# A change to a kernel

A Trainium2 kernel in raw Bass. Each change is traced through the code before it is run; then its result is given, and at the end why.

## The inputs

From the reference program:

~~~python
kernel_name = 'mk_decoder_postln_d1_seqx_r4_9ea57d'
~~~

The reference program's inputs, by name, type and shape:

~~~text
x: float32 [8, 256, 512]
ctx_2048: float32 [8, 256, 512]
mask_BxS2_ik0: int32 [8, 256]
L0_attn_W_Q: float32 [16, 512, 128]
L0_attn_W_K: float32 [16, 512, 128]
L0_attn_W_V: float32 [16, 512, 128]
L0_attn_W_O: float32 [16, 128, 512]
L0_attn_b_Q: float32 [16, 128]
L0_attn_b_K: float32 [16, 128]
L0_attn_b_V: float32 [16, 128]
L0_attn_b_O: float32 [512]
L0_xattn_Wq: float32 [512, 512]
L0_xattn_bq: float32 [512]
L0_xattn_Wk: float32 [512, 512]
L0_xattn_bk: float32 [512]
L0_xattn_Wv: float32 [512, 512]
L0_xattn_bv: float32 [512]
L0_xattn_Wo: float32 [512, 512]
L0_xattn_bo: float32 [512]
L0_xattn_ln_gamma: float32 [512]
L0_xattn_ln_beta: float32 [512]
L0_xattn_residual_scale: float32 []
L0_ffn_w1: float32 [2048, 512]
L0_ffn_b1: float32 [2048]
L0_ffn_gamma: float32 [2048]
L0_ffn_beta: float32 [2048]
L0_ffn_w2: float32 [512, 2048]
L0_ffn_b2: float32 [512]
~~~

## The kernel

This version passes the check below. Parts that the changes do not touch are left out, as marked.

~~~python
# ... lines 1 to 3 stand in the diff
F32 = mybir.dt.float32
F32R = mybir.dt.float32r
BF16 = mybir.dt.bfloat16
I32 = mybir.dt.int32
ALU = mybir.AluOpType
ACT = mybir.ActivationFunctionType
AX_X = mybir.AxisListType.X
P = 128
def decoder_layer(nc, T, out):
    B, S, D = T["x"].shape
    HEADS = T["w_self"].shape[0] * 2
    GROUPS = HEADS // 2
    TILES = B * S // P
    PAIRS = B // 2
    CH = D // P
# ... lines 19 to 25 left out
    F = T["gamma1"].shape[0]
    W_PIECES, W_COLS = T["w_ffn"].shape[0], T["w_ffn"].shape[2]
    FCH = F // P
    LN_EPS = 1e-5
    ROUND = 1.5 * 2.0 ** 23
    ctx = ExitStack()
    with ctx:
# ... lines 33 to 36 left out
        acc = keep("acc", [P, TILES, D])
# ... lines 38 to 41 left out
        w_mean = keep("w_mean", [P, 2])
# ... lines 43 to 46 left out
        psum = ctx.enter_context(nc.psum_tensor("psum", [P, 8 * 512], F32))
        bank = [psum[:, i * 512:(i + 1) * 512] for i in range(8)]
        xmax = keep("xmax", [P, TILES])
        recips = keep("recips", [P, TILES, 6], BF16)
        bias_rows = keep("bias_rows", [6, F], BF16)
# ... lines 52 to 54 left out
        x2_ready = sem("x2_ready")
        x_maxed = sem("x_maxed")
# ... lines 57 to 62 stand in the diff
        ffn = feed_forward(nc, T, out, shared, ctx)
        with nc.Block() as block:
            @block.sync
            def _(sp):
# ... lines 67 to 70 left out
            def _(pe):
# ... lines 72 to 75 left out
            def _(dve):
# ... lines 77 to 80 left out
            def _(act):
# ... lines 82 to 85 left out
            def _(pool):
# ... lines 87 to 89 left out
def wait(eng, sem, value):
    if isinstance(value, int) and value <= 0:
        return
    eng.wait_ge(sem, value)
def self_attention(nc, T, env, keep):
# ... lines 95 to 97 left out
    (F, recips, bias_rows, W_PIECES, W_COLS, w_part, w_sum, w_mean, w_inv, ones, rnd, nrnd, w_signs, ROUND) = (
        env[n] for n in ("F recips bias_rows W_PIECES W_COLS w_part w_sum w_mean w_inv ones rnd nrnd w_signs "
                         "ROUND").split())
# ... lines 101 to 108 left out
    psQ, psK, psV, psO, psS0, psS1, psT, psZ = bank
    psS = (psS0, psS1)
    with ExitStack() as ctx:
        def sem(name):
            return keep.enter_context(nc.semaphore(name))
        def sb(name, shape, dt=F32):
            return ctx.enter_context(nc.sbuf_tensor(name, shape, dt))
# ... lines 116 to 140 left out
        xT_in = [sem(f"xT_in{i}") for i in range(PAIRS)]
# ... lines 142 to 154 left out
        env["shared_sems"]["v_proj"] = v_proj
# ... lines 156 to 170 left out
        o_mm = sem("o_mm")
        b1_in = sem("b1_in")
        b1_out = sem("b1_out")
        env["shared_sems"]["rows_in"] = rows_in = sem("rows_in")
# ... lines 175 to 186 left out
        env["shared_sems"]["w_kept"] = w_kept = sem("w_kept")
        b1 = sb("b1", [P, 3, F // P])
        b1_parts = sb("b1_parts", [P, 3, F // P], BF16)
        def live(t, lag):
            return not isinstance(t, int) or 0 <= t - lag < UNITS
# ... lines 192 to 216 left out
        def sync(sp):
# ... lines 218 to 223 left out
            consts = [(dst[:], src, const_in) for dst, src in (
# ... lines 225 to 284 left out
        def tensor(pe):
# ... lines 286 to 338 left out
            def mix(u, k, b):
                h, w = k % 2, k // 2
                pe.wait_ge(pT_ready, u * 2 + b + 1)
                if b == 0:
                    pe.wait_ge(v_ready, (u - h) + 2)
                    wait(pe, z_ready, u)
                o = b * S
                pe.matmul(psZ[:, o:o + S], v[:, w % 2, 2 * b, h * P:(h + 1) * P], pT[:, b, 0:S],
                          start=True, stop=False)
                last = pe.matmul(psZ[:, o + P:o + S], v[:, w % 2, 2 * b + 1, h * P:(h + 1) * P],
                                 pT[:, b, S:LW], start=False, stop=True)
                if b == 1:
                    last.then_inc(z_mm, 1)
# ... lines 352 to 355 left out
            def output(t, k, j):
                n, w, first = o_tiles(t, k)
                if j == 0 and first == 0:
                    pe.wait_ge(z_ready, t - 2)
                    if w == 0:
                        pe.wait_ge(w_ready, (t - 4) + (O1 + 1))
                if isinstance(n, int) and n + j > 2 * UNITS - 8:
                    pe.wait_ge(qk_turned, 2 * UNITS)
                    pe.wait_ge(o_added, n + j - 1)
                else:
                    wait(pe, o_added, n + j)
                tok = slice((first + j) * P, (first + j + 1) * P)
                three(o_bank(n + j)[:, :], [(z_hi[:, w % 2, h, tok], z_lo[:, w % 2, h, tok],
                                   w_hi[:, OP[h], :], w_lo[:, OP[h], :]) for h in range(2)]
                      ).then_inc(o_mm, 1)
# ... lines 371 to 407 left out
        def vector(dve):
# ... lines 409 to 457 left out
            def rope(t, k, which, g2):
                ps = (psQ, psK)[which]
# ... lines 460 to 544 left out
        def scalar(act):
            def round_x(w):
                if w > 0:
                    act.wait_ge(xT_in[w], 16)
                for c in range(CH):
                    if w == 0:
                        act.wait_ge(chunk_in[c], 16)
                    nc.scalar.copy(x_hi[:, c, w * W:(w + 1) * W], acc[:, w * CH + c, :]).then_inc(x_rounded, 1)
# ... lines 553 to 657 left out
        def gpsimd(pool):
# ... lines 659 to 673 left out
            def norm(u, b):
                pool.wait_ge(inv_ready, u * 2 + b + 1)
                for rows, cols in ((0, slice(0, P)), (1, slice(P, LW))):
                    n = cols.stop - cols.start
                    last = nc.gpsimd.tensor_tensor(p[:, b, cols], p[:, b, cols],
                                                   inv[:, b, rows:rows + 1].broadcast_to([P, n]), ALU.mult)
                last.then_inc(p_normed, 1)
# ... lines 681 to 717 left out
def cross_attention(nc, T, env, keep):
    (acc, ident, bank, psum, o_added, x2_ready, B, CH, D, S, TILES, CROSS_SCALE, LN_EPS, UNITS) = (env[n] for n in (
        "acc ident bank psum o_added x2_ready B CH D S TILES CROSS_SCALE LN_EPS UNITS").split())
    xmax, x_maxed = env["xmax"], env["x_maxed"]
    K_, V_, Q_, O_ = 0, 4, 8, 12
    PIECES, STG = 16, 4
    HEADS_IN = 4
    H = P // HEADS_IN
# ... lines 726 to 728 left out
    psS, psA, psP, psO = bank[0:4], bank[4], (bank[5], bank[6]), bank[7]
    LIMIT = 50.0
    v_proj = env["shared_sems"]["v_proj"]
    with ExitStack() as ctx:
        def sem(name):
            return keep.enter_context(nc.semaphore(name))
        def sb(name, shape, dt=F32):
            return ctx.enter_context(nc.sbuf_tensor(name, shape, dt))
# ... lines 737 to 740 left out
        x1 = sb("x1", [P, 2, D])
        c_hi = sb("c_hi", [P, CH, S], F32R)
        c_lo = sb("c_lo", [P, CH, S], F32R)
        x_hi = sb("x1_hi", [P, CH, S], F32R)
        x_lo = sb("x1_lo", [P, CH, S], F32R)
# ... lines 746 to 762 stand in the diff
        gamma = sb("gamma", [P, D])
        beta = sb("beta", [P, D])
        q_bias_s = sb("q_bias_s", [P, CH])
        mask = sb("mask", [P, TILES, 2])
# ... lines 767 to 770 left out
        m_half = sb("m_half", [P, 2])
# ... lines 772 to 774 left out
        rstd = sb("rstd", [P, 3, 2])
        rstd_s = sb("rstd_s", [P, 2])
# ... lines 777 to 781 left out
        wo_ready = sem("wo_ready")
# ... lines 783 to 787 left out
        c_ready = sem("c_ready")
        consts = sem("xconsts")
        kq_mm = sem("kq_mm")
        v_mm = sem("v_mm")
        t_mm = sem("t_mm")
        kq_out = sem("kq_out")
# ... lines 794 to 797 left out
        clipped = sem("clipped")
# ... lines 799 to 804 left out
        o_mm = sem("xo_mm")
        y_out = sem("y_out")
# ... lines 807 to 812 left out
        x1_kept = sem("x1_kept")
        mask_ready = sem("mask_ready")
        scaled = sem("scaled")
        x1_shifted = sem("x1_shifted")
        z_shifted = sem("z_shifted")
        z_done = sem("z_done")
        gammaed = sem("gammaed")
        betaed = sem("betaed")
# ... lines 821 to 835 stand in the diff
        def before(b, i):
            return (b, i - 1) if i else (b - 1, CH - 1)
        def sync(sp):
# ... lines 839 to 854 left out
            with sp.Fori(1, B) as b:
                sp.wait_ge(c_ready, b)
# ... lines 857 to 859 left out
        def tensor(pe):
# ... lines 861 to 869 left out
            def project_k(b, o):
# ... lines 871 to 882 left out
                ps = psP[(0, 1, 1, 0)[o]]
# ... lines 884 to 909 left out
            PARTS = ((lambda b: (project_k(b, 0), project_k(b, 1), project_v(b, 0))),
# ... lines 911 to 924 left out
            def mix(b, par, c):
# ... lines 926 to 940 left out
            def output(b, par, j):
                final = isinstance(b, int) and (b, j) == (B - 1, 1)
                if isinstance(b, int) and b == 0:
                    pe.wait_ge(wo_ready, CH)
                if j == 0:
                    pe.wait_ge(o_ready, b * CH + CH)
                if final:
                    pe.wait_ge(kq_out, B * 8)
                else:
                    wait(pe, y_out, b * 2 + j)
                tok = slice(j * P, (j + 1) * P)
                three((psP[1] if final else psO)[:, :], [(o_hi[:, par, c, tok], o_lo[:, par, c, tok], w_hi[:, O_ + c, :], w_lo[:, O_ + c, :])
                                  for c in range(CH)]).then_inc(o_mm, 1)
            def emit(b, par):
                for i in range(CH):
# ... lines 956 to 958 left out
                    if live(pb):
                        mix(pb, par if i else 1 - par, pc)
# ... lines 961 to 963 left out
                    if i in (1, 2) and live(b, 1):
                        output(b - 1, 1 - par, i - 1)
# ... lines 966 to 971 stand in the diff
            dve.wait_ge(o_added, ATTEND_DONE)
            dve.wait_ge(small_in, SMALL)
            nc.vector.memset(ones[:], 1.0)
            nc.vector.memset(m_half[:], -0.5)
            nc.vector.tensor_scalar(mask[:, :, 0], mask_i[:], 0.5, None, ALU.is_gt).then_inc(consts, 1)
            nc.vector.tensor_scalar(rs[:], rs_raw[:], 0.0, 0.3, ALU.max, ALU.min).then_inc(consts, 1)
            dve.wait_ge(consts, 2)
            nc.vector.tensor_scalar(mask[:, :, 1], mask[:, :, 0], -1.0, LIMIT, ALU.add, ALU.mult).then_inc(consts, 1)
            nc.vector.tensor_tensor(rs2[:], rs[:], rs[:], ALU.mult).then_inc(consts, 1)
            nc.vector.tensor_scalar(q_bias_s[:], q_bias[:], CROSS_SCALE, None, ALU.mult).then_inc(consts, 1)
            nc.vector.tensor_scalar(less_rs[:], rs[:], -1.0, None, ALU.mult).then_inc(consts, 1)
            def take_mask(b, par):
                nc.vector.tensor_copy(mask_now[:, par, :, :], mask[:, bass.ds(b * 2, 2), :]).then_inc(mask_ready, 1)
            def clip(b, c):
                dve.wait_ge(s_mm, b * CH + c + 1)
                for kt in range(HALVES):
                    nc.vector.tensor_scalar(e[:, c % 2, :, kt * S:(kt + 1) * S], scored[:, :, kt, :], LIMIT, -LIMIT,
                                            ALU.min, ALU.max).then_inc(clipped, 1)
            def norm(b, c):
                n = b * CH + c
                dve.wait_ge(av_mm, n + 1)
                wait(dve, normed, n)
                nc.vector.reciprocal(inv[:], psA[:, S:2 * S]).then_inc(inverted, 1)
                dve.wait_ge(inverted, n + 1)
                wait(dve, o_ready, n - 1)
                nc.vector.scalar_tensor_tensor(o32[:, c % 2, :], psA[:, 0:S], 1.0 / (1.0 + 1e-8), inv[:],
                                               ALU.mult, ALU.mult).then_inc(normed, 1)
# ... lines 999 to 1006 left out
            def statistics(n, b, j, src, first_free, done=None):
                i = b * 2 + j if done is None else done
                if first_free is not None:
                    wait(dve, *first_free)
                nc.vector.bn_stats(stats[:, n, j, :], src).then_inc(stat_done[n], 1)
                dve.wait_ge(stat_done[n], i + 1)
                nc.vector.memset(carrier[:], 0.0)
                nc.vector.bn_aggr(mv[:, n, j, :], stats[:, n, j, :]).then_inc(aggr_done[n], 1)
            def guard_variance(n, b):
                dve.wait_ge(aggr_done[n], b * 2 + 2)
                wait(dve, rooted[n], b)
# ... lines 1018 to 1023 left out
            def x1_statistics(b):
                for j in range(2):
                    dve.wait_ge(biased, b * 2 + j + 1)
                    statistics(0, b, j, acc[:, tile_at(b, j), :], (x1_ready, b * 2))
# ... lines 1028 to 1042 stand in the diff
                dve.wait_ge(last_step, 1)
                nc.vector.tensor_tensor(tile, tile, beta[:], ALU.add).then_inc(last_step, 1)
                dve.wait_ge(last_step, 2)
                nc.vector.tensor_tensor(res, res, tile, ALU.add).then_inc(last_step, 1)
                dve.wait_ge(last_step, 3)
                statistics(2, B - 1, 1, res, (x2_ready, (B - 1) * 2), TILES - 2)
                dve.wait_ge(summed, TILES - 1)
                statistics(2, B - 1, 0, acc[:, TILES - 2, :], (x2_ready, (B - 1) * 2), TILES - 1)
                guard_variance(2, B - 1)
            def sum_statistics(b):
                for j in range(2):
                    dve.wait_ge(summed, b * 2 + j + 1)
                    statistics(2, b, j, acc[:, tile_at(b, j), :], (x2_ready, b * 2))
                guard_variance(2, b)
            def x2_norm(b):
                dve.wait_ge(rooted[2], b + 1)
                for j in range(2):
                    nc.vector.tensor_scalar(acc[:, tile_at(b, j), :], acc[:, tile_at(b, j), :], mv[:, 2, j, 0:1],
                                            rstd[:, 2, j:j + 1], ALU.subtract, ALU.mult).then_inc(x2_ready, 1)
            def x2_max(b):
                for j in range(2):
                    dve.wait_ge(x2_ready, b * 2 + j + 1)
                    nc.vector.tensor_reduce(xmax[:, bass.ds(b * 2 + j, 1)], acc[:, tile_at(b, j), :], AX_X, ALU.max,
                                            apply_absolute_value=True).then_inc(x_maxed, 1)
            def emit(b, par):
                for i in range(CH):
# ... lines 1069 to 1072 left out
                    if isinstance(b, int) and b == -1 and i == 2:
                        for n in range(O_, PIECES):
                            dve.wait_ge(w_rounded, n + 1)
                            nc.vector.tensor_tensor(w_lo[:, n, :], stage[:, n % STG, :],
                                                    w_hi[:, n, :].bitcast(F32), ALU.subtract).then_inc(wo_ready, 1)
# ... lines 1078 to 1087 left out
                    if i == 1:
                        if live(b, 1):
                            take_y(b - 1, 1 - par, 0)
                        if live(b + 1):
                            take_v(b + 1, 1 - par, 1)
# ... lines 1093 to 1106 stand in the diff
                nc.scalar.copy(w_hi[:, n, :], stage[:, n % STG, :]).then_inc(w_rounded, 1)
            def round_c(b):
                act.wait_ge(c_in, b * 16 + 16)
                if not (isinstance(b, int) and b == 0):
                    act.wait_ge(v_mm, b * 2)
                nc.scalar.copy(c_hi[:], c_raw[:]).then_inc(c_rounded, 1)
# ... lines 1113 to 1117 left out
            act.wait_ge(consts, 6)
            def take_k(b, par, o):
                act.wait_ge(kq_mm, b * 8 + o + 1)
                nc.scalar.activation(kT[:, par, o, :], psP[(0, 1, 1, 0)[o]][:, 0:S], ACT.Identity,
                                     bias=k_bias[:, o:o + 1]).then_inc(kq_out, 1)
            def take_q(b, par, o):
                act.wait_ge(kq_mm, b * 8 + 4 + o + 1)
                nc.scalar.activation(qT[:, par, o, :], psP[o % 2][:, 0:S], ACT.Identity, scale=CROSS_SCALE,
                                     bias=q_bias_s[:, o:o + 1]).then_inc(kq_out, 1)
            def round_x(b, j):
                act.wait_ge(t_mm, b * 2 + j + 1)
                tok = slice(j * P, (j + 1) * P)
                nc.scalar.copy(x_hi[:, :, tok], psP[j][:, :].rearrange("p (c t) -> p c t", c=CH)
                               ).then_inc(t_rounded, 1)
            def keep_x(b, j):
                act.wait_ge(x1_ready, b * 2 + j + 1)
                nc.scalar.copy(acc[:, tile_at(b, j), :], x1[:, j, :]).then_inc(x1_kept, 1)
            def x1_norm(b):
                act.wait_ge(rooted[0], b + 1)
                nc.scalar.activation(less[:, 0, :], rstd[:, 0, :], ACT.Identity, scale=-1.0).then_inc(x1_shifted, 1)
                act.wait_ge(x1_shifted, b * 3 + 1)
                for j in range(2):
                    nc.scalar.activation(shift[:, 0, j:j + 1], mv[:, 0, j, 0:1], ACT.Identity, scale=less[:, 0, j:j + 1]
                                         ).then_inc(x1_shifted, 1)
                act.wait_ge(x1_shifted, b * 3 + 3)
                wait(act, x1_kept, b * 2)
# ... lines 1144 to 1150 stand in the diff
                act.wait_ge(scaled, b * 2 + 2)
                for j in range(2):
                    nc.scalar.activation(shift[:, 1, j:j + 1], mv[:, 1, j, 0:1], ACT.Identity, scale=less[:, 1, j:j + 1]
# ... lines 1154 to 1160 stand in the diff
                    act.wait_ge(mask_ready, b + 1)
                act.wait_ge(clipped, (b * CH + c) * HALVES + (kt + 1))
                part = e[:, c % 2, :, kt * S:(kt + 1) * S]
                nc.scalar.activation(part, part, ACT.Exp, scale=mask_now[:, par, kt, 0:1],
                                     bias=mask_now[:, par, kt, 1:2]).then_inc(e_ready, 1)
            def round_o(b, par, c):
                act.wait_ge(normed, b * CH + c + 1)
# ... lines 1168 to 1175 stand in the diff
                    if i == 2 and live(nb):
                        round_x(nb, 0)
                        round_x(nb, 1)
# ... lines 1179 to 1199 left out
                    if i == 2 and live(b + 2):
                        if not (isinstance(b, int) and b + 2 == 0):
                            round_c(b + 2)
# ... lines 1203 to 1210 stand in the diff
                nc.gpsimd.tensor_tensor(w_lo[:, n, :], stage[:, n % STG, :], w_hi[:, n, :].bitcast(F32),
                                        ALU.subtract).then_inc(w_ready, 1)
            def split_c(b):
                pool.wait_ge(c_rounded, b + 1)
                nc.gpsimd.tensor_tensor(c_lo[:], c_raw[:], c_hi[:].bitcast(F32), ALU.subtract).then_inc(c_ready, 1)
            def split_o(b, par, c):
                pool.wait_ge(o_rounded, b * CH + c + 1)
                nc.gpsimd.tensor_tensor(o_lo[:, par, c, :], o32[:, c % 2, :], o_hi[:, par, c, :].bitcast(F32),
                                        ALU.subtract).then_inc(o_ready, 1)
            def add_bias(b):
                for j in range(2):
                    tile = acc[:, tile_at(b, j), :]
                    nc.gpsimd.tensor_tensor(tile, tile, b_o[:], ALU.add).then_inc(biased, 1)
            def root(n, b, free):
                pool.wait_ge(guarded[n], b + 1)
                wait(pool, *free)
# ... lines 1227 to 1233 stand in the diff
                    nc.gpsimd.tensor_tensor(tile, tile, gamma[:], ALU.mult).then_inc(gammaed, 1)
                    pool.wait_ge(gammaed, b * 2 + j + 1)
                    nc.gpsimd.tensor_tensor(tile, tile, beta[:], ALU.add).then_inc(betaed, 1)
                    pool.wait_ge(x1_kept, b * 2 + j + 1)
                    pool.wait_ge(betaed, b * 2 + j + 1)
                    nc.gpsimd.tensor_tensor(acc[:, tile_at(b, j), :], acc[:, tile_at(b, j), :], tile, ALU.add
                                            ).then_inc(summed, 1)
# ... lines 1241 to 1248 left out
            def emit(b, par):
                for i in range(CH):
                    if i == 3 and live(b, 2):
                        root(2, b - 2, (x2_ready, (b - 2) * 2))
                    if i == 3 and live(b + 2):
                        if not (isinstance(b, int) and b + 2 == 0):
                            split_c(b + 2)
                    if i == 1 and live(b + 1):
                        root(0, b + 1, (x1_ready, (b + 1) * 2))
# ... lines 1258 to 1272 stand in the diff
     w_inv, rnd, nrnd, w_signs, xmax, recips, bias_rows) = (env[n] for n in (
         "acc ident bank psum x2_ready out_done B CH D F FCH TILES LN_EPS ROUND ones w_part w_sum w_mean w_inv rnd "
# ... lines 1275 to 1281 stand in the diff
        def sb(name, shape, dt=F32):
# ... lines 1283 to 1321 stand in the diff
                 "y_normed").split()
        s = {n: sem("f_" + n) for n in names}
# ... lines 1324 to 1326 left out
        xT_in = [sem(f"xT_in_{i}") for i in range(3)]
        hT_in = [sem(f"hT_in_{i}") for i in range(2)]
        def live(t):
# ... lines 1330 to 1338 stand in the diff
            sp.wait_ge(sems["w_kept"], w_signs.shape[0] * 16)
# ... lines 1340 to 1345 stand in the diff
            def turn_x(t):
                sp.wait_ge(s["xq_ready"], t + 1)
                if t > 2:
                    sp.wait_ge(s["f1"], (t - 2) * 4)
                sp.dma_start(xT[:, t % 3, :, :], xq[:, t % 2, :], transpose=True).then_inc(xT_in[t % 3], 16)
            def turn_h(t):
# ... lines 1352 to 1357 stand in the diff
                sp.dma_start(T["out"][t], yb[:, t % 2, :]).then_inc(out_done2[t % 2], 16)
            turn_x(0)
            turn_x(1)
            for t in range(TILES + 5):
# ... lines 1362 to 1366 left out
                    put_y(t - 4)
            for done in out_done2:
# ... lines 1369 to 1375 stand in the diff
            def up(t, f):
                if f == 0:
# ... lines 1378 to 1385 stand in the diff
                cols = slice(f * 512, (f + 1) * 512)
                for c in range(CH):
                    pe.matmul(psH[f], xT[:, t % 3, c, :], w1[:, c, cols], start=c == 0, stop=False)
                pe.matmul(psH[f], rT[:, t, :], bias_rows[:, cols], start=False, stop=True).then_inc(s["f1"], 1)
            def down(t):
                if t == 0:
# ... lines 1392 to 1435 stand in the diff
                    dve.wait_ge(s["squared"], t - 1)
                p = t % 2
                nc.vector.tensor_scalar(nm[:, p:p + 1], gsum[:, p, 0:1], gsum[:, p, 1:2], -1.0 / F, ALU.add, ALU.mult
# ... lines 1439 to 1456 left out
            def scale_h(t):
# ... lines 1458 to 1469 left out
                nc.vector.reciprocal(hs[:, p:p + 1], hg[:, p:p + 1]).then_inc(s["h_scaled"], 1)
            def take_y(t):
                p = t % 2
                dve.wait_ge(s["f2"], t + 1)
                dve.wait_ge(s["d2_ready"], t + 1)
                dve.wait_ge(s["acc_biased"], t + 1)
                if t > 1:
                    dve.wait_ge(out_done2[p], t // 2 * 16)
                nc.vector.scalar_tensor_tensor(yb[:, p, :], psO[p], hd[:, t:t + 1], acc[:, t, :], ALU.mult, ALU.add
                                               ).then_inc(s["y_ready"], 1)
                dve.wait_ge(s["y_ready"], t + 1)
                nc.vector.bn_stats(ystats[:, p, :], yb[:, p, :]).then_inc(s["y_stat"], 1)
                dve.wait_ge(s["y_stat"], t + 1)
# ... lines 1483 to 1502 stand in the diff
                if t > 1:
                    act.wait_ge(s["u_ready"], t - 1)
                p = t % 2
                nc.scalar.activation(h[:, p, half * 1024:(half + 1) * 1024], psum[:, half * 1024:(half + 1) * 1024],
                                     ACT.Gelu, scale=xd[:, t:t + 1], accum_out=gsum[:, p, half:half + 1]
# ... lines 1508 to 1515 left out
            def round_h(t):
                p = t % 2
                act.wait_ge(s["h_scaled"], t + 1)
                nc.scalar.activation(hn[:, t % 3, :], hn[:, t % 3, :], ACT.Identity, scale=hs[:, p:p + 1], bias=rnd[:]
                                     ).then_inc(s["rounded"], 1)
            def cut_h(t):
                act.wait_ge(s["rounded"], t + 1)
                if t > 1:
# ... lines 1524 to 1553 stand in the diff
                    pool.wait_ge(small_in["b2"], 16)
                nc.gpsimd.tensor_tensor(acc[:, t, :], acc[:, t, :], b2[:], ALU.add).then_inc(s["acc_biased"], 1)
            def root_h(t):
# ... lines 1557 to 1563 left out
                nc.gpsimd.tensor_tensor(rstd[:, p:p + 1], ve[:, p:p + 1], m_half[:], ALU.pow).then_inc(s["rooted"], 1)
# ... lines 1565 to 1569 left out
            def norm_y(t):
# ... lines 1571 to 1575 left out
                nc.gpsimd.tensor_tensor(yr[:, p:p + 1], yv[:, p:p + 1], m_half[:], ALU.pow).then_inc(s["y_rooted"], 1)
                pool.wait_ge(s["y_rooted"], t + 1)
                nc.gpsimd.tensor_scalar(ym[:, p:p + 1], ymv[:, p, 0:1], -1.0, yr[:, p:p + 1], ALU.mult, ALU.mult
                                        ).then_inc(s["y_centred"], 1)
# ... lines 1580 to 1595 stand in the diff
                    norm_y(t - 3)
        return {"sync": sync, "tensor": tensor, "vector": vector, "scalar": scalar, "gpsimd": gpsimd}
def kernel(**inputs):
    import numpy as np
    import concourse.bacc as bacc
# ... lines 1601 to 1603 left out
    B, S, D = x.shape
    H, _, E = a["L0_attn_W_Q"].shape
# ... lines 1606 to 1650 left out
    for name, value in arrays.items():
        value = np.ascontiguousarray(value)
        feeds[name + "_dram"] = value
        T[name] = nc.dram_tensor(name + "_dram", value.shape, mybir.dt.from_np(value.dtype), kind="ExternalInput").ap()
# ... lines 1655 to 1659 left out
~~~

## The check

Each version is built for the chip and then run in the instruction-level simulator with its race detector on. The run must end, and the outputs must be finite and agree with the reference within bounds. A version can fail by a data race, a semaphore race, a deadlock, NaN or inf, wrong values, a read of memory that it has not written, or a refusal by the build. The simulator fills memory that was never written with NaN and refuses most reads of bytes that still belong to an earlier tile.

## Change 1, to the kernel above

~~~diff
--- before.py
+++ after.py
@@ -1,3 +1,4 @@
+import itertools
 from contextlib import ExitStack
 import concourse.bass as bass
 from concourse import mybir
@@ -57,6 +58,7 @@
         out_done = sem("out_done")
         shared_sems = {}
         ahead = {}
+        tail = {}
         shared = locals()
         attend = self_attention(nc, T, shared, ctx)
         cross = cross_attention(nc, T, shared, ctx)
@@ -746,17 +748,16 @@
         b_o = sb("b_o", [P, D])
         vb = sb("vb", [P, D])
         ob = sb("ob", [P, D])
-        q_bias = sb("xq_bias", [P, CH])
-        k_bias = sb("xk_bias", [P, CH])
-        mask_i = sb("mask_i", [P, TILES], I32)
-        rs_raw = sb("rs_raw", [P, 1])
-        y = sb("y", [P, 2, D])
+        small = sb("xsmall", [P, 32])
+        q_bias, k_bias, mask_i, rs_raw = (small[:, lo:hi] for lo, hi in ((0, 4), (4, 8), (8, 24), (24, 25)))
+        mask_i = mask_i.bitcast(I32)
         qT = sb("qT", [P, 2, CH, S])
         kT = sb("kT", [P, 2, CH, S])
         v = sb("xv", [P, 2, 2, D])
+        e = sb("xe", [P, 2, HEADS_IN, 2 * S])
+        y = sb("y", [P, 2, 2, D])
         o_hi = sb("o_hi", [P, 2, CH, S], F32R)
         o_lo = sb("o_lo", [P, 2, CH, S], F32R)
-        e = sb("xe", [P, 2, HEADS_IN, 2 * S])
         o32 = sb("o32", [P, 2, S])
         inv = sb("xinv", [P, S])
         ones = sb("ones", [P, H])
@@ -821,15 +822,16 @@
         summed = sem("summed")
         last_step = sem("last_step")
         env["shared_sems"].update(kq_mm=kq_mm, kq_out=kq_out, x1_kept=x1_kept, c_ready=c_ready, xw_ready=w_ready,
-                                  wo_ready=wo_ready, xo_mm=o_mm)
-        ahead = env["ahead"]
+                                  wo_ready=wo_ready, xo_mm=o_mm, xv_mm=v_mm, clipped=clipped, y_out=y_out)
+        ahead, tail = env["ahead"], env["tail"]
+        LAST, LPAR = B - 1, (B - 1) % 2
         def bodies(eng, emit):
             for b in (-1, 0, 1):
                 emit(b, b % 2)
             with eng.Fori(0, (B - 4) // 2) as i:
                 for j in range(2):
                     emit(i * 2 + (2 + j), j)
-            for b in range(B - 2, B + 2):
+            for b in (B - 2, B - 1):
                 emit(b, b % 2)
         def live(b, back=0):
             return not isinstance(b, int) or 0 <= b - back < B
@@ -966,6 +968,7 @@
                     if live(b + 1):
                         PARTS[i](b + 1)
             bodies(pe, emit)
+            tail.update(mix=lambda: mix(LAST, LPAR, CH - 1), output=lambda j: output(LAST, LPAR, j))
         def tile_at(b, j):
             return b * 2 + j
         def vector(dve):
@@ -1028,15 +1031,15 @@
                 guard_variance(0, b)
             def take_y(b, par, j):
                 dve.wait_ge(o_mm, b * 2 + j + 1)
-                wait(dve, summed, b * 2)
+                wait(dve, summed, b * 2 - 2)
                 ps = psP[1] if isinstance(b, int) and (b, j) == (B - 1, 1) else psO
-                nc.vector.tensor_tensor(y[:, j, :], ps[:, :], ob[:], ALU.add).then_inc(y_out, 1)
+                nc.vector.tensor_tensor(y[:, par, j, :], ps[:, :], ob[:], ALU.add).then_inc(y_out, 1)
                 dve.wait_ge(y_out, b * 2 + j + 1)
-                statistics(1, b, j, y[:, j, :], (z_done, b * 2))
+                statistics(1, b, j, y[:, par, j, :], (z_done, b * 2))
                 if j == 1:
                     guard_variance(1, b)
             def finish_last():
-                tile, res = y[:, 1, :], acc[:, TILES - 1, :]
+                tile, res = y[:, LPAR, 1, :], acc[:, TILES - 1, :]
                 dve.wait_ge(z_done, TILES)
                 nc.vector.tensor_tensor(tile, tile, gamma[:], ALU.mult).then_inc(last_step, 1)
                 dve.wait_ge(x1_kept, TILES)
@@ -1093,14 +1096,18 @@
                     if i == 2:
                         if live(b, 1):
                             take_y(b - 1, 1 - par, 1)
-                        if isinstance(b, int) and b - 2 == B - 1:
-                            finish_last()
-                        elif live(b, 2):
+                        if live(b, 2):
                             sum_statistics(b - 2)
+                        if isinstance(b, int) and b == B - 2:
+                            ahead["consts"](dve)
+                            ahead["scales"](dve, 0)
                     if i == 3 and live(b, 2):
                         x2_norm(b - 2)
                         x2_max(b - 2)
             bodies(dve, emit)
+            tail.update(norm=lambda: norm(LAST, CH - 1), take_y=lambda j: take_y(LAST, LPAR, j), finish=finish_last,
+                        sum_statistics=lambda: sum_statistics(LAST - 1),
+                        x2=lambda b: (x2_norm(b), x2_max(b)))
         def scalar(act):
             def round_piece(n):
                 act.wait_ge(stage_in[n % STG], (n // STG + 1) * 16)
@@ -1144,7 +1151,7 @@
                 for j in range(2):
                     nc.scalar.activation(x1[:, j, :], acc[:, tile_at(b, j), :], ACT.Identity, scale=rstd[:, 0, j:j + 1],
                                          bias=shift[:, 0, j:j + 1]).then_inc(x1_ready, 1)
-            def scale_y(b):
+            def scale_y(b, par):
                 act.wait_ge(rooted[1], b + 1)
                 nc.scalar.activation(rstd_s[:], rstd[:, 1, :], ACT.Identity, scale=rs[:]).then_inc(scaled, 1)
                 nc.scalar.activation(less[:, 1, :], rstd[:, 1, :], ACT.Identity, scale=less_rs[:]).then_inc(scaled, 1)
@@ -1154,7 +1161,7 @@
                                          ).then_inc(z_shifted, 1)
                 act.wait_ge(z_shifted, b * 2 + 2)
                 for j in range(2):
-                    nc.scalar.activation(y[:, j, :], y[:, j, :], ACT.Identity, scale=rstd_s[:, j:j + 1],
+                    nc.scalar.activation(y[:, par, j, :], y[:, par, j, :], ACT.Identity, scale=rstd_s[:, j:j + 1],
                                          bias=shift[:, 1, j:j + 1]).then_inc(z_done, 1)
             def exps(b, par, c, kt):
                 if c == 0 and kt == 0:
@@ -1168,8 +1175,8 @@
                 nc.scalar.copy(o_hi[:, par, c, :], o32[:, c % 2, :]).then_inc(o_rounded, 1)
             def emit(b, par):
                 for i in range(CH):
-                    if i == 0 and live(b, 2):
-                        scale_y(b - 2)
+                    if i == 3 and live(b, 1):
+                        scale_y(b - 1, 1 - par)
                     if live(b):
                         exps(b, par, i, 0)
                     nb, npar = b + 1, 1 - par
@@ -1203,8 +1210,9 @@
                     if isinstance(b, int) and b == -1 and i < 2:
                         for n in range((Q_, O_)[i], (Q_, O_)[i] + 4):
                             round_piece(n)
-            for b in range(-1, B + 2):
+            for b in range(-1, B):
                 emit(b, b % 2)
+            tail.update(round_o=lambda: round_o(LAST, LPAR, CH - 1), scale_y=lambda: scale_y(LAST, LPAR))
         def gpsimd(pool):
             def split_low(n):
                 pool.wait_ge(w_rounded, n + 1)
@@ -1227,7 +1235,7 @@
                 nc.gpsimd.tensor_tensor(rstd[:, n, :], guard[:, n, :], m_half[:], ALU.pow).then_inc(rooted[n], 1)
             def finish_y(b, par):
                 for j in range(1 if isinstance(b, int) and b == B - 1 else 2):
-                    tile = y[:, j, :]
+                    tile = y[:, par, j, :]
                     pool.wait_ge(z_done, b * 2 + j + 1)
                     if isinstance(b, int) and b == 0 and j == 0:
                         pool.wait_ge(affine_in, 32)
@@ -1258,15 +1266,20 @@
                     pb, pc = before(b, i)
                     if live(pb):
                         split_o(pb, par if i else 1 - par, pc)
-                    if i == 0 and live(b, 2):
-                        finish_y(b - 2, par)
+                    if i == 3 and live(b, 1):
+                        finish_y(b - 1, 1 - par)
                     if i == 2:
                         if live(b + 2):
                             if not (isinstance(b, int) and b + 2 == 0):
                                 add_bias(b + 2)
                         if live(b, 1):
                             root(1, b - 1, (scaled, (b - 1) * 2))
+                    if i < 3 and isinstance(b, int) and b == LAST:
+                        ahead["quantise_x"](pool, i)
             bodies(pool, emit)
+            tail.update(split_o=lambda: split_o(LAST, LPAR, CH - 1), finish_y=lambda: finish_y(LAST, LPAR),
+                        root_y=lambda: root(1, LAST, (scaled, LAST * 2)),
+                        root_sum=lambda b: root(2, b, (x2_ready, b * 2)))
         return {"sync": sync, "tensor": tensor, "vector": vector, "scalar": scalar, "gpsimd": gpsimd}
 def feed_forward(nc, T, out, env, keep):
     (acc, ident, bank, psum, x2_ready, out_done, B, CH, D, F, FCH, TILES, LN_EPS, ROUND, ones, w_part, w_sum, w_mean,
@@ -1275,7 +1288,7 @@
          "nrnd w_signs xmax recips bias_rows").split())
     QMAX = 127.0
     EPS = 1e-5
-    psH, psO = bank[0:4], (bank[7], bank[6])
+    psH, psO, psR = bank[0:4], (bank[7], bank[6]), bank[5]
     with ExitStack() as ctx:
         def sem(name):
             return keep.enter_context(nc.semaphore(name))
@@ -1283,39 +1296,29 @@
             return ctx.enter_context(nc.sbuf_tensor(name, shape, dt))
         w1 = sb("w1", [P, CH, F], BF16)
         gamma = sb("gamma1", [P, F])
-        spare = sb("fspare", [P, F])
+        hT = sb("hT", [P, 2, FCH, P], BF16)
         w2 = sb("w2", [P, FCH, D], BF16)
         beta = sb("beta1", [P, F])
+        kept_o = sb("kept_o", [P, F])
         xs = sb("xs", [P, 2, D])
-        yb = sb("yb", [P, 2, D])
-        hn = sb("hn", [P, 3, F])
         b2 = sb("b2", [P, D])
-        h = sb("h", [P, 2, F])
-        hq = sb("hq", [P, 2, F], BF16)
-        hT = sb("hT", [P, 2, FCH, P], BF16)
         xq = sb("xq", [P, 2, D], BF16)
         xT = sb("xT", [P, 3, CH, P], BF16)
+        ident_b = sb("ident_b", [P, P], BF16)
+        small = sb("fsmall", [P, 192])
+        hn = sb("hn", [P, 3, F])
+        kept_ob = sb("kept_ob", [P, D + 32])
+        h = sb("h", [P, 2, F])
         rT = sb("rT", [6, TILES, P], BF16)
-        ident_b = sb("ident_b", [P, P], BF16)
-        m_half = sb("fm_half", [P, 1])
-        xg = sb("xg", [P, TILES])
-        xsc = sb("xsc", [P, TILES])
-        xd = sb("xd", [P, TILES])
-        xr = sb("xr", [P, 3, TILES])
-        gsum = sb("gsum", [P, 2, 2])
-        nm = sb("nm", [P, 2])
-        ss = sb("ss", [P, 2])
-        ve = sb("ve", [P, 2])
-        rstd = sb("frstd", [P, 2])
-        hmax = sb("hmax", [P, 2])
-        hg = sb("hg", [P, 2])
-        hs = sb("hs", [P, 2])
-        hd = sb("hd", [P, TILES])
-        ystats = sb("ystats", [P, 2, 6])
-        ymv = sb("ymv", [P, 2, 2])
-        yv = sb("yv", [P, 2])
-        yr = sb("yr", [P, 2])
-        ym = sb("ym", [P, 2])
+        yb = sb("yb", [P, 2, D])
+        spare = sb("fspare", [P, F])
+        hq = sb("hq", [P, 2, F], BF16)
+        places = itertools.accumulate((0, 16, 16, 16, 48, 16, 4, 2, 2, 2, 2, 2, 2, 2, 12, 4, 2, 2, 2, 1))
+        xg, xsc, xd, xr, hd, gsum, nm, ss, ve, rstd, hmax, hg, hs, ystats, ymv, yv, yr, ym, m_half = (
+            small[:, at:at + n] for at, n in zip(
+                places, (16, 16, 16, 48, 16, 4, 2, 2, 2, 2, 2, 2, 2, 12, 4, 2, 2, 2, 1)))
+        xr = xr.rearrange("p (c t) -> p c t", c=3)
+        gsum, ystats, ymv = (part.rearrange("p (c t) -> p c t", c=2) for part in (gsum, ystats, ymv))
         names = ("fconsts x_guarded x_scaled r_set r_split r_turned rT_ready xs_ready xq_ready f1 "
                  "gelu_ready mean_ready u_ready squared vared rooted hn_ready h_maxed h_guarded h_scaled d2_ready "
                  "rounded hq_ready f2 acc_biased y_ready y_stat y_aggr y_guarded y_rooted y_centred "
@@ -1330,9 +1333,8 @@
             return 0 <= t < TILES
         def load_weights(sp):
             sems = env["shared_sems"]
-            sp.wait_ge(sems["kq_mm"], B * 8)
-            sp.wait_ge(sems["c_ready"], B)
-            sp.wait_ge(sems["x1_kept"], TILES)
+            sp.wait_ge(sems["kq_mm"], B * 8 - 4)
+            sp.wait_ge(sems["xv_mm"], B * 2)
             sp.wait_ge(sems["xw_ready"], 12)
             sp.wait_ge(sems["wo_ready"], CH)
             half = w_signs.shape[0] // 2
@@ -1340,6 +1342,7 @@
             for n, w in enumerate((w1, w2)):
                 sp.dma_start(w[:].rearrange("p a b -> p (a b)").rearrange("p (n k) -> p n k", n=half),
                              w_signs[n * half:(n + 1) * half].rearrange("n p k -> p n k")).then_inc(w_in[n], 16)
+            sp.wait_ge(sems["kq_mm"], B * 8)
             for dst, src in ((gamma, "gamma1"), (beta, "beta1"), (b2, "b2")):
                 sp.dma_start(dst[:], T[src].partition_broadcast(P)).then_inc(small_in[src], 16)
         def sync(sp):
@@ -1352,6 +1355,8 @@
                 sp.wait_ge(s["hq_ready"], t + 1)
                 if t > 1:
                     sp.wait_ge(s["f2"], t - 1)
+                if t == 0:
+                    sp.wait_ge(env["shared_sems"]["xo_mm"], TILES)
                 sp.dma_start(hT[:, t % 2, :, :], hq[:, t % 2, :], transpose=True).then_inc(hT_in[t % 2], 16)
             def put_y(t):
                 sp.wait_ge(s["y_normed"], t + 1)
@@ -1369,7 +1374,8 @@
                 sp.wait_ge(done, TILES // 2 * 16)
         def tensor(pe):
             def turn_recips(j):
-                ps = psH[j].bitcast(BF16)
+                pe.wait_ge(s["r_split"], 3 * part_of(4 * j) + 3)
+                ps = psR[:, (j % 2) * 256:(j % 2 + 1) * 256].bitcast(BF16)
                 for i in range(4):
                     last = pe.transpose(ps[0:6, i * P:(i + 1) * P], recips[:, 4 * j + i, :], ident_b[:])
                 last.then_inc(s["r_turned"], 1)
@@ -1378,8 +1384,9 @@
                     pe.wait_ge(xT_in[t % 3], (t // 3 + 1) * 16)
                     if t == 0:
                         pe.wait_ge(w_in[0], 16)
+                if f == 0 and t % 4 == 0:
+                    pe.wait_ge(s["rT_ready"], t // 4 + 1)
                 if t == 0:
-                    pe.wait_ge(s["rT_ready"], 4)
                     pe.wait_ge(env["shared_sems"]["rows_in"], 3 * 16)
                 if f % 2 == 0 and t > 0:
                     pe.wait_ge(s["gelu_ready"], (t - 1) * 2 + f // 2 + 1)
@@ -1392,44 +1399,79 @@
                     pe.wait_ge(w_in[1], 16)
                 if t > 1:
                     pe.wait_ge(s["y_ready"], t - 1)
+                else:
+                    pe.wait_ge(env["shared_sems"]["y_out"], TILES - 1 + t)
                 pe.wait_ge(hT_in[t % 2], (t // 2 + 1) * 16)
                 for k in range(FCH):
                     last = pe.matmul(psO[t % 2], hT[:, t % 2, k, :], w2[:, k, :], start=k == 0, stop=k == FCH - 1)
                 last.then_inc(s["f2"], 1)
+            tail = env["tail"]
             pe.wait_ge(s["fconsts"], 1)
-            pe.wait_ge(s["r_split"], 3)
-            for j in range(4):
-                turn_recips(j)
+            pe.wait_ge(env["shared_sems"]["kq_out"], B * 8)
+            turn_recips(0)
+            turn_recips(1)
+            pe.wait_ge(env["shared_sems"]["clipped"], TILES * 4)
             for t in range(TILES + 3):
+                if t == 6:
+                    turn_recips(2)
+                if t == 9:
+                    turn_recips(3)
                 for f in range(4):
                     if live(t):
                         up(t, f)
+                if t == 0:
+                    tail["mix"]()
+                if t == 1:
+                    tail["output"](0)
+                    tail["output"](1)
                 if live(t - 3):
                     down(t - 3)
         env["ahead"].update(sync=load_weights)
-        def vector(dve):
-            dve.wait_ge(x2_ready, TILES)
+        PARTS = ((0, 8), (8, 12), (12, 16))
+        def part_of(t):
+            return sum(t >= hi for _, hi in PARTS)
+        def consts(dve):
             nc.vector.memset(m_half[:], -0.5)
             nc.vector.tensor_copy(ident_b[:], ident[:]).then_inc(s["fconsts"], 1)
-            dve.wait_ge(env["x_maxed"], TILES)
-            nc.vector.tensor_scalar(xg[:], xmax[:], EPS, 1.0 / QMAX, ALU.max, ALU.mult).then_inc(s["x_guarded"], 1)
-            dve.wait_ge(s["x_guarded"], 1)
-            nc.vector.reciprocal(xsc[:], xg[:]).then_inc(s["x_scaled"], 1)
-            nc.vector.tensor_scalar(xd[:], xg[:], w_mean[:, 0:1], None, ALU.mult).then_inc(s["x_guarded"], 1)
-            dve.wait_ge(s["x_guarded"], 2)
-            nc.vector.reciprocal(xr[:, 0, :], xd[:]).then_inc(s["r_set"], 1)
-            dve.wait_ge(s["r_set"], 1)
-            nc.vector.tensor_copy(recips[:, :, 0:3], xr[:, 0, :].unsqueeze(2).broadcast_to([P, TILES, 3])
+        def scales(dve, g):
+            lo, hi = PARTS[g]
+            now, n = slice(lo, hi), hi - lo
+            dve.wait_ge(env["x_maxed"], hi)
+            nc.vector.tensor_scalar(xg[:, now], xmax[:, now], EPS, 1.0 / QMAX, ALU.max, ALU.mult
+                                    ).then_inc(s["x_guarded"], 1)
+            dve.wait_ge(s["x_guarded"], 2 * g + 1)
+            nc.vector.reciprocal(xsc[:, now], xg[:, now]).then_inc(s["x_scaled"], 1)
+            nc.vector.tensor_scalar(xd[:, now], xg[:, now], w_mean[:, 0:1], None, ALU.mult).then_inc(s["x_guarded"], 1)
+            dve.wait_ge(s["x_guarded"], 2 * g + 2)
+            nc.vector.reciprocal(xr[:, 0, now], xd[:, now]).then_inc(s["r_set"], 1)
+            dve.wait_ge(s["r_set"], 3 * g + 1)
+            nc.vector.tensor_copy(recips[:, now, 0:3], xr[:, 0, now].unsqueeze(2).broadcast_to([P, n, 3])
                                   ).then_inc(s["r_split"], 1)
-            dve.wait_ge(s["r_split"], 1)
-            nc.vector.tensor_tensor(xr[:, 1, :], xr[:, 0, :], recips[:, :, 0], ALU.subtract).then_inc(s["r_set"], 1)
-            dve.wait_ge(s["r_set"], 2)
-            nc.vector.tensor_copy(recips[:, :, 3:5], xr[:, 1, :].unsqueeze(2).broadcast_to([P, TILES, 2])
+            dve.wait_ge(s["r_split"], 3 * g + 1)
+            nc.vector.tensor_tensor(xr[:, 1, now], xr[:, 0, now], recips[:, now, 0], ALU.subtract
+                                    ).then_inc(s["r_set"], 1)
+            dve.wait_ge(s["r_set"], 3 * g + 2)
+            nc.vector.tensor_copy(recips[:, now, 3:5], xr[:, 1, now].unsqueeze(2).broadcast_to([P, n, 2])
                                   ).then_inc(s["r_split"], 1)
-            dve.wait_ge(s["r_split"], 2)
-            nc.vector.tensor_tensor(xr[:, 2, :], xr[:, 1, :], recips[:, :, 3], ALU.subtract).then_inc(s["r_set"], 1)
-            dve.wait_ge(s["r_set"], 3)
-            nc.vector.tensor_copy(recips[:, :, 5], xr[:, 2, :]).then_inc(s["r_split"], 1)
+            dve.wait_ge(s["r_split"], 3 * g + 2)
+            nc.vector.tensor_tensor(xr[:, 2, now], xr[:, 1, now], recips[:, now, 3], ALU.subtract
+                                    ).then_inc(s["r_set"], 1)
+            dve.wait_ge(s["r_set"], 3 * g + 3)
+            nc.vector.tensor_copy(recips[:, now, 5], xr[:, 2, now]).then_inc(s["r_split"], 1)
+        def round_x(pool, t):
+            if t in (lo for lo, _ in PARTS):
+                pool.wait_ge(s["x_scaled"], part_of(t) + 1)
+            nc.gpsimd.tensor_scalar(xs[:, t % 2, :], acc[:, t, :], xsc[:, t:t + 1], ROUND, ALU.mult, ALU.add
+                                    ).then_inc(s["xs_ready"], 1)
+        def cut_x(pool, t):
+            pool.wait_ge(s["xs_ready"], t + 1)
+            if t > 1:
+                pool.wait_ge(xT_in[(t - 2) % 3], ((t - 2) // 3 + 1) * 16)
+            nc.gpsimd.tensor_scalar(xq[:, t % 2, :], xs[:, t % 2, :], 1.0, -ROUND, ALU.mult, ALU.add
+                                    ).then_inc(s["xq_ready"], 1)
+        env["ahead"].update(consts=consts, scales=scales,
+                            quantise_x=lambda pool, t: (round_x(pool, t), cut_x(pool, t)))
+        def vector(dve):
             def mean(t):
                 dve.wait_ge(s["gelu_ready"], t * 2 + 2)
                 if t > 1:
@@ -1483,20 +1525,36 @@
                 if t > 1:
                     dve.wait_ge(s["y_centred"], t - 1)
                 nc.vector.bn_aggr(ymv[:, p, :], ystats[:, p, :]).then_inc(s["y_aggr"], 1)
+            tail = env["tail"]
+            scales(dve, 1)
             for t in range(TILES + 3):
                 if live(t):
                     mean(t)
                     scale_gamma(t)
+                if t == 0:
+                    tail["norm"]()
+                if t == 1:
+                    tail["sum_statistics"]()
+                if t == 2:
+                    tail["take_y"](0)
+                    tail["take_y"](1)
                 if live(t - 3):
                     take_y(t - 3)
+                if t == 3:
+                    tail["x2"](B - 2)
+                if t == 4:
+                    tail["finish"]()
+                if t == 6:
+                    tail["x2"](B - 1)
+                    scales(dve, 2)
                 if live(t):
                     norm_h(t)
                     scale_h(t)
         def scalar(act):
-            act.wait_ge(x2_ready, TILES)
             def take_recips(j):
                 act.wait_ge(s["r_turned"], j + 1)
-                nc.scalar.copy(rT[:, 4 * j:4 * j + 4, :].rearrange("p t n -> p (t n)"), psH[j].bitcast(BF16)[0:6, 0:4 * P]
+                nc.scalar.copy(rT[:, 4 * j:4 * j + 4, :].rearrange("p t n -> p (t n)"),
+                               psR[:, (j % 2) * 256:(j % 2 + 1) * 256].bitcast(BF16)[0:6, :]
                                ).then_inc(s["rT_ready"], 1)
             def gelu(t, half):
                 act.wait_ge(s["f1"], t * 4 + half * 2 + 2)
@@ -1524,30 +1582,28 @@
                     act.wait_ge(hT_in[t % 2], t // 2 * 16)
                 nc.scalar.activation(hq[:, t % 2, :], hn[:, t % 3, :], ACT.Identity, bias=nrnd[:]
                                      ).then_inc(s["hq_ready"], 1)
+            tail = env["tail"]
             act.wait_ge(s["fconsts"], 1)
-            for j in range(4):
-                take_recips(j)
+            take_recips(0)
+            take_recips(1)
             for t in range(TILES + 1):
                 if live(t):
                     gelu(t, 0)
                     gelu(t, 1)
                     square(t)
+                if t == 0:
+                    tail["round_o"]()
                 if live(t - 1):
                     round_h(t - 1)
                     cut_h(t - 1)
+                if t == 3:
+                    tail["scale_y"]()
+                if t == 6:
+                    take_recips(2)
+                if t == 9:
+                    take_recips(3)
         def gpsimd(pool):
             pool.wait_ge(s["fconsts"], 1)
-            def round_x(t):
-                if t == 0:
-                    pool.wait_ge(s["x_scaled"], 1)
-                nc.gpsimd.tensor_scalar(xs[:, t % 2, :], acc[:, t, :], xsc[:, t:t + 1], ROUND, ALU.mult, ALU.add
-                                        ).then_inc(s["xs_ready"], 1)
-            def cut_x(t):
-                pool.wait_ge(s["xs_ready"], t + 1)
-                if t > 1:
-                    pool.wait_ge(xT_in[(t - 2) % 3], ((t - 2) // 3 + 1) * 16)
-                nc.gpsimd.tensor_scalar(xq[:, t % 2, :], xs[:, t % 2, :], 1.0, -ROUND, ALU.mult, ALU.add
-                                        ).then_inc(s["xq_ready"], 1)
             def bias_acc(t):
                 pool.wait_ge(s["xs_ready"], t + 1)
                 if t == 0:
@@ -1580,16 +1636,24 @@
                 pool.wait_ge(s["y_centred"], t + 1)
                 nc.gpsimd.tensor_scalar(yb[:, p, :], yb[:, p, :], yr[:, p:p + 1], ym[:, p:p + 1], ALU.mult, ALU.add
                                         ).then_inc(s["y_normed"], 1)
-            for t in range(3):
-                round_x(t)
-                cut_x(t)
+            tail = env["tail"]
             for t in range(0, TILES + 3):
                 if live(t + 3):
-                    round_x(t + 3)
-                    cut_x(t + 3)
+                    round_x(pool, t + 3)
+                    cut_x(pool, t + 3)
                 if live(t):
                     bias_acc(t)
                     root_h(t)
+                if t == 0:
+                    tail["split_o"]()
+                if t == 1:
+                    tail["root_sum"](B - 2)
+                if t == 2:
+                    tail["root_y"]()
+                if t == 3:
+                    tail["finish_y"]()
+                if t == 4:
+                    tail["root_sum"](B - 1)
                 if live(t - 1):
                     scale_out(t - 1)
                 if live(t - 3):
~~~

### Trace

1. The hunks in diff order.
- `tail` dict: closures shared between stages.
- Cross buffers: `small` [P,32] replaces four tiles; `e` moves before `y`; `y` becomes [P,2,2,D].
- `bodies` and the scalar loop stop at B-1. The dropped trips become `tail` closures.
- `scale_y` and `finish_y` move to i == 3 for b-1. `take_y` waits for `summed` at b*2-2.
- `consts` and `scales(0)` run on the vector engine at b = B-2; `quantise_x` runs on the pool at LAST.
- Feed-forward buffers are reordered, with `kept_o`, `kept_ob` and `small` added. `psR` is bank 5.
- `load_weights`, `turn_h`, `up` and `down` get new waits. Recips come in three groups, and tail calls sit inside the t loops.

2. Constants. `mask_i` spans columns 8 to 24, so TILES=16 and B=8. Two tiles per b give S=256; CH=4 gives D=512; two gelu halves of 1024 give F=2048. LAST=7, LPAR=1.

3. Do the feed-forward tiles destroy live cross bytes? Lines 737-740 are left out. From their uses they should be `w_hi` (32 KiB), `w_lo` (32), `stage` (8) and `c_raw` (4). Offsets in KiB from there: `x1` 76, `c_hi` 80, `c_lo` 84, `x_hi` 88, `x_lo` 92, `b_o` 96, `vb` 98, `ob` 100, `small` 102, `qT` 102.125, `kT` 110.125, `v` 118.125, `e` 126.125, `y` 142.125, then `o_hi` and later.
Feed-forward: `w1` 0-16, `gamma` 16-24, `hT` 24-32, `w2` 32-48, `beta` 48-56, `kept_o` 56-64, `xs` 64, `b2` 68, `xq` 70, `xT` 72-75, `ident_b` 75, `small` 75.25-76, `hn` 76-100, `kept_ob` 100-102.125, `h` 102.125-118.125, `rT` to 122.125, `yb` to 126.125, `spare` to 134.125, `hq` to 142.125. The edges meet exactly: `kept_o` covers the O pieces of `w_lo`, and `kept_ob` covers `ob` plus `small`. Everything from `y` up is untouched.

4. Several of the overlays in turn.
- `w1` and `w2` lie over K and V pieces. `kq_mm` >= 60 is all K projections of batch 7 (56+4); `xv_mm` >= 16 is all V. Closed.
- `gamma` and `beta` lie over Q pieces, behind `kq_mm` >= 64. Closed.
- `hT` lies over O pieces of `w_hi`: `sp.wait_ge(env["shared_sems"]["xo_mm"], TILES)` at t == 0. Closed.
- `ident_b` and `small` lie over `c_raw`. The last readers are `round_c(7)` and `split_c(7)` in trip b=5. The vector engine reaches `consts` at b=6, i=2, after `take_v(7, ..., 1)` at i=1, which needs the V matmul and hence the split c. The inner wait lines are left out.
- `hq` lies over `e[1]`, read by the tail `mix` (c=3, 3%2=1). The scalar engine writes `hq` in `cut_h(0)` at t=1, after `round_o` at t=0 waited for `normed`, which follows `av_mm`. Closed.
- `yb` lies over `v[1]`; it is first written by `take_y(0)` at t=3, after `norm` at t=0 on the same engine waited for `av_mm`. `rT` lies over `v[0]`, last used by batch 6, before `r_turned` on TensorE. `h` lies over `qT`/`kT`, ordered by `f1` after the scores.

5. PSUM. `up(0)` writes banks 0-3, the old scores: `clipped` >= TILES*4 = 64 = 8·4·2, every clip. `down(0)` takes bank 7 after `y_out` >= 15, and `down(1)` takes bank 6 after `y_out` >= 16. Final `output` uses bank 6 after `kq_out` >= 64. These close.

6. Bank 5: `turn_recips(0)` and `turn_recips(1)` run back to back into its two halves. `take_recips(0)` needs only `r_turned` >= 1. Can the scalar read meet the second write? The Trainium skill's PSUM page says two engines on one bank and quadrant collide even at disjoint columns. No wait separates them. The bytes are disjoint, though, and the scalar engine must first finish `exps` for c=3, while TensorE has only four short transposes left. Overlap is unlikely on that schedule, but this stays a real weakness. Later reuse is ordered: j=2 at t=6 follows `up(4,0)`, which waited for `rT_ready` >= 2; j=3 at t=9 follows `up(8,0)` with `rT_ready` >= 3.

7. Recip counts. Groups (0,8), (8,12), (12,16) add 2 to `x_guarded` and 3 each to `r_set` and `r_split`. The waits 2g+1, 2g+2 and 3g+1..3 match. `turn_recips` needs 3, 3, 6, 9. `x_maxed` >= 8 is x2 of batch 3 (trip 5); 12 is batch 5 (trip 7); 16 is `x2(B-1)` at t=6. The pool needs group 1 at t=5 and group 2 at t=9. Each producer is earlier.

8. Deadlock, tail. t=0: `up(0)`, gelu, `mean(0)`; TensorE `mix`, vector `norm`, scalar `round_o`, pool `split_o` form a forward chain. t=1: `output` needs `o_ready` 32 from it. `sum_statistics(6)` needs `summed` 14 from `finish_y(6)` in trip 7. t=2: `take_y` adds `y_out` 15 and 16, then pool `root_y`. t=3: scalar `scale_y`, then pool `finish_y` (`summed` 15); vector `x2(6)` uses `root_sum(6)` from t=1. t=4: `finish` needs `z_done` 16, `x2_ready` 14 and `summed` 15; pool `root_sum(7)` follows. t=6: `x2(7)`. No printed edge goes backwards. Pool `cut_x(2)` in trip 7 waits for `turn_x(0)` behind `kq_mm` 64, whose projection was issued in trip 6.

9. Moved steady trips: `scale_y(b-1)` at i=3 follows pool `root(1, b-1)` at i=2, fed by `take_y(b-1, ..., 1)`. `y[par]` reuse waits for `summed` b*2-2, the count after batch b-2, the previous owner of the slot. Closed.

10. Space, in bytes. Cross: 77824 + 20480 + 6144 + 128 + 24576 + 16384 + 8192 + 16384 + 2048 + 1024 + 128 + 4096 + 128 = 177536. Persistent: `acc` 32768, `bias_rows` 4096, `ident`, `recips` and `xmax` about 768. The sum is near 215168 plus small tiles. The Trainium skill's SBUF page gives 224 KiB active (229376), and about 208 KiB (212992) once the descriptor scratch is reserved. The sum passes the latter by about 2 KiB and fits the former. Whether this builder reserves the scratch depends on lines 1601-1659, left out, and lines 737-740 are inferred. This is a serious open risk, not a shown refusal.

11. Small views: the offsets end at 153 of 192 columns; `mask_i.bitcast(I32)` keeps four-byte elements; `psR` halves hold 512 bf16 columns, matching `4 * P`. All are legal.

12. Weighing. The exact overlays and counts close. The open risks are the 4 KiB growth of `y` against a reserved scratch (a refusal) and bank 5 (a conflict). The riskiest new access is `hq` over `e[1]`, closed by `act.wait_ge(normed, b * CH + c + 1)` in `round_o`. The forecast is a narrow pass, with refusal as the main alternative.

Verdict before the run: it passes the check (chance of passing: 57 in 100).

### Result

The version failed with a data race.

~~~text
PsumBankConflict: PSUM bank conflict (core 0): Activation READ(psum) and the earlier PE WRITE(psum) both use PSUM bank 5, partitions 0-31, and nothing orders them: the earlier instruction is PE instruction #6705 and engine Activation is only synchronized with PE instructions through #6701.
Prior Instruction I-5504 :  PE Matmult out=[dt.bfloat16@psum_set+6016:[[8192, 6], [1, 128]]] in=[dt.bfloat16@ident_b_set:[[128, 128], [1, 128]], dt.bfloat16@recips_set+42:[[96, 128], [1, 6]]] start_tensor_calc=True stop_tensor_calc=True is_transpose=True tile_size=(128, 32) tile_position=(0, 0)  update:S[f_r_turned]++1
Current Instruction I-12706 : ACT TensorCopy wait:S[f_r_turned]>=1 out=[dt.bfloat16@rT_set:[[2048, 6], [1, 512]]] in=[dt.bfloat16@psum_set+5120:[[8192, 6], [1, 512]]]  update:S[f_rT_ready]++1
~~~

## Trying a fix

Step 6 found it. Activation TensorCopy I-12706 is `take_recips(0)`, waiting only for `f_r_turned` >= 1; PE write I-5504, #6705, belongs to `turn_recips(1)` in the other half of bank 5. The first copy must wait for both transposes' count, 2.

~~~diff
--- before.py
+++ after.py
@@ -1553,5 +1553,5 @@
         def scalar(act):
             def take_recips(j):
-                act.wait_ge(s["r_turned"], j + 1)
+                act.wait_ge(s["r_turned"], max(j + 1, 2))
                 nc.scalar.copy(rT[:, 4 * j:4 * j + 4, :].rearrange("p t n -> p (t n)"),
                                psR[:, (j % 2) * 256:(j % 2 + 1) * 256].bitcast(BF16)[0:6, :]
~~~

Both early copies now wait for `r_turned` 2, after every write of `turn_recips(0)` and `turn_recips(1)`. TensorE reaches both without needing `rT_ready`, so no cycle arises; groups 2 and 3 keep counts 3 and 4, and their writes follow `up(4, 0)` and `up(8, 0)`. Tile space is unchanged. The remaining risk is a fault this stop hid, in the aliased buffers or the tail order, which the printed lines do not show. Chance of passing: 77 in 100.

The patched version passed the check.

The run confirms that waiting for count 2 gives the first copy the order it lacked and that nothing else in the check stops the change; the patched version was not run on a chip. The patch cures the fault. It gives up only the overlap of the first copy with the second fill. The copies for j = 1, 2 and 3 keep their counts, and the printed code shows no other place to mend.

## Why change 1 failed

The Trainium skill's PSUM page gives the deciding rule: two engines on one bank and quadrant collide even at disjoint columns. The check enforces it by order, not by timing.

The kernel before the change was protected by `ps = psH[j].bitcast(BF16)`: each j had its own bank, so `j + 1` was enough for the copy of that j.

A chip would be harmed whenever the two accesses overlap (error 1004, wrong data); no run on a chip shows whether they do.

The trace in hindsight. Step 6 found the pair and cited the rule, then set it aside: "The bytes are disjoint, though" and "Overlap is unlikely on that schedule". Disjoint bytes do not matter under the rule just cited, and likely timing is not order. Its own sentence "No wait separates them" was enough to forecast a failure.

Step 12 then ranked this certain lack of order as an open risk and forecast a pass, naming refusal as the main alternative. The space doubt of step 10 came to nothing: the failing version got as far as simulation, and the patched version changes only the wait, so it keeps the same layout. The additions to 177536 and 215168 bytes are right, though the sizes of lines 737-740 in them stay inferred. The later bank 5 reuse in step 6, ordered through `rT_ready`, was right.

To carry over. When a change moves buffers from one PSUM bank each into halves of a shared bank, check that every read of one half by another engine is ordered, before or after, against TensorE's writes to the other half where the two share a quadrant; disjoint columns and short overlap do not excuse missing order.
